# A change to a kernel

A Trainium2 kernel in raw Bass. Each change is traced through the code before it is run; then its result is given, and at the end why.

## The inputs

From the reference program:

~~~python
kernel_name = 'mk_seq_postln_d1_jaxref_r4_c0cd9e'
~~~

The reference program's inputs, by name, type and shape:

~~~text
L0_attn_x: float32 [8, 512, 256]
L0_attn_w_qkv: float32 [768, 256]
L0_attn_w_proj: float32 [256, 256]
L0_attn_q_norm_w: float32 [16]
L0_attn_k_norm_w: float32 [16]
L0_ffn_norm_weight: float32 [256]
L0_ffn_router_w: float32 [8, 256]
L0_ffn_sw1: float32 [256, 1024]
L0_ffn_sb1: float32 [1024]
L0_ffn_sw2: float32 [1024, 256]
L0_ffn_sb2: float32 [256]
L0_ffn_ew1: float32 [8, 256, 1024]
L0_ffn_eb1: float32 [8, 1024]
L0_ffn_ew2: float32 [8, 1024, 256]
L0_ffn_eb2: float32 [8, 256]
~~~

## The kernel

This version passes the check below. Parts that the changes do not touch are left out, as marked.

~~~python
from contextlib import ExitStack
import numpy as np
import concourse.bass as bass
from concourse import mybir
ALU = mybir.AluOpType
ACT = mybir.ActivationFunctionType
AX = mybir.AxisListType
F32 = mybir.dt.float32
F16 = mybir.dt.float16
BF16 = mybir.dt.bfloat16
I32 = mybir.dt.int32
U32 = mybir.dt.uint32
P = 128
NB, T, D = 8, 512, 256
NH, HD = 16, 16
NT = T // P
DC = D // P
NTOK = NB * T
NTILE = NTOK // P
ROPE_THETA = 32.0
RMS_EPS = 1e-6
LN_EPS = 1e-5
FFN_EPS = 1e-8
ATT_SCALE = HD ** -0.5
WS = 16.0
# ... lines 26 to 28 left out
NE, H = 8, 1024
HC = H // P
SHARED = NE
TT = 256
REGION = NTOK + TT
TOPK = 2
N_SHARED = NTOK // TT
N_EARLY = 6
N_LATE = N_SHARED - N_EARLY
N_ROUTED = (TOPK * NTOK) // TT + NE - 1
N_TILES = N_ROUTED + N_LATE
# ... lines 40 to 44 left out
CH = H
# ... lines 46 to 54 left out
def pair(u):
    return slice(2 * u, 2 * u + 2)
# ... lines 57 to 59 left out
NPOS = 20
# ... lines 61 to 68 left out
AV = (6, 11, 16, 21)
# ... lines 70 to 75 left out
XN_ROWS_LAST = (37, 41)
XN = (42, 48)
LG = (52,)
WEIGH = (54,)
# ... lines 80 to 85 stand in the diff
LOAD_XIN = (20,)
LOAD_XT = (-51,)
UNITS = tuple(range(NPOS))
CHUNK_AT = 6
# ... lines 90 to 92 left out
TABLE = NPOS * (NB - 1) + 57
# ... lines 94 to 104 left out
    TR: ((-33, -28, -27, -26), (7, 10, 14, 18)),
}
def position(offsets, c, i):
    if offsets in OPENING and c < 2:
# ... lines 109 to 117 stand in the diff
    return [(c, i) for i in range(len(offsets)) for c in range(NB) if position(offsets, c, i) == g]
CHUNKS = tuple(range(4 * LATE_E)) + tuple(range(4 * NE, N_CHUNKS))
N_RAW = N_CHUNKS - len(CHUNKS)
assert CHUNK_AT + (len(CHUNKS) - 1) * CHUNK_GAP <= EARLY_IN - 7 and len(CHUNKS) % 2 == 0
def rows_due(g):
    return [(c, u) for c in range(NB) for u, off in enumerate(XN_ROWS if c < NB - 2 else XN_ROWS_LAST) if NPOS * c + off == g]
def chunk_due(g):
    return [k for k in range(len(CHUNKS)) if CHUNK_AT + k * CHUNK_GAP == g]
def early_order():
    pieces = [("H", 0, 0), ("H", 0, 1)]
    for m in range(1, N_EARLY):
        pieces += [("H", m, 0), ("H", m, 1), ("O", m - 1, 0), ("O", m - 1, 1)]
    return pieces + [("O", N_EARLY - 1, 0), ("O", N_EARLY - 1, 1)]
EARLY = tuple(zip(EARLY_AT, early_order()))
assert len(EARLY_AT) == 4 * N_EARLY and list(EARLY_AT) == sorted(EARLY_AT) and N_EARLY % 2 == 0
# ... lines 133 to 136 left out
DEEP = 6
SPREAD = ("E0", "L0 E1", "L1 E2", "L2 E3", "L3 E4", "L4 E5", "L5", "L6", "L7", "L8 L9")
assert len(SPREAD) == N_LATE
JOBS = [(int(j[1:]), None) if j[0] == "E" else (N_EARLY + int(j[1:]), N_ROUTED + int(j[1:]))
        for step in SPREAD for j in step.split()]
assert sorted(t for t, _ in JOBS) == list(range(N_SHARED)) and JOBS[-1][1] == N_TILES - 1
def jobs_of(i):
    k = i - N_ROUTED
    lo = sum(len(step.split()) for step in SPREAD[:k])
    return range(lo, lo + len(SPREAD[k].split()))
# ... lines 147 to 162 left out
def bank_order():
    nth = {}
    for bank, kinds in BANKS.items():
        jobs = sorted((position(offsets, c, i), name, c, i) for name, offsets in kinds
# ... lines 167 to 172 left out
def program(nc, a, S, keep):
    with ExitStack() as ctx:
        def sb(name, shape, dt):
            return ctx.enter_context(nc.sbuf_tensor(name, shape, dt))
        def ps(name, cols):
            return ctx.enter_context(nc.psum_tensor(name, [P, cols], F32))
# ... lines 179 to 208 left out
        y0 = sb("y0", [P, NT, D], F32)
# ... lines 210 to 218 left out
        mhalf = keep["mhalf"]
# ... lines 220 to 232 left out
        mv = sb("mv", [P, NT, 2], F32)
        vv = sb("vv", [P, NT, 7], F32)
# ... lines 235 to 241 left out
        pr = sb("pr", [P, NT, 2], F32)
# ... lines 243 to 247 left out
        slots = (ps("slot0", 1024), ps("slot1", 1024))
# ... lines 249 to 252 left out
    with ExitStack() as ctx:
        def sb(name, shape, dt):
            return ctx.enter_context(nc.sbuf_tensor(name, shape, dt))
        def ps(name, cols):
            return ctx.enter_context(nc.psum_tensor(name, [P, cols], F32))
        hf = sb("hf", [P, HC, TT], F32)
        hh = sb("hh", [P, 2, 2, HC, TT], F16)
# ... lines 260 to 267 left out
        with ExitStack() as once:
            def scratch(name, shape, dt):
                return once.enter_context(nc.sbuf_tensor(name, shape, dt))
# ... lines 271 to 298 left out
        acc = [final(1).rearrange("p (j d) -> p j d", j=2) for _ in range(DEEP)]
        res = [final(1).rearrange("p (j d) -> p j d", j=2) for _ in range(DEEP)]
        ob = [final(1).rearrange("p (j d) -> p j d", j=2) for _ in range(DEEP)]
        st = sb("st", [P, DEEP, 2, 6], F32)
        mean_var = sb("mean_var", [P, DEEP, 2, 2], F32)
        var_eps = sb("var_eps", [P, DEEP, 2], F32)
# ... lines 305 to 310 stand in the diff
        ybank = [ps(f"yb{i}", 512) for i in range(2)]
        tr = [ps(f"tr{i}", 512) for i in range(2)]
        def qk_bank(c, t):
            if c == 0:
                return slots[t // 2][:, (t % 2) * 2 * D:(t % 2 + 1) * 2 * D]
# ... lines 316 to 358 left out
        with nc.Block() as block:
# ... lines 360 to 511 left out
            def _(pool):
# ... lines 513 to 540 left out
                pool.tensor_copy(xnh[:, :, :, 2 * D + 1:2 * D + 2].rearrange("p b t o -> p (b t) o"),
                                 line_i[:].unsqueeze(1).broadcast_to([P, 2 * NT, 1])).then_inc(S("tagged"), 1)
                hd2 = HD // 2
                def swap(n):
# ... lines 545 to 552 left out
                    pool.tensor_tensor(r1[:, :, :, 0:hd2], q4[:, :, :, hd2:HD],
                                       stab[:, t, :, 0:hd2].unsqueeze(2).broadcast_to([P, 2, NH, hd2]),
                                       ALU.mult).then_inc(S("swap_done"), 1)
                    pool.tensor_tensor(r1[:, :, :, hd2:HD], q4[:, :, :, 0:hd2],
                                       stab[:, t, :, hd2:HD].unsqueeze(2).broadcast_to([P, 2, NH, hd2]),
                                       ALU.mult).then_inc(S("swap_done"), 1)
# ... lines 559 to 563 left out
                def nat_twice(n):
                    pool.wait_ge(S("nat_lo"), n + 1)
                    q, k = halves_words(n)[:, 0], halves_words(n)[:, 1]
                    pool.tensor_copy(q[:, :, HD:2 * HD], q[:, :, 0:HD]).then_inc(S("nat_ready"), 1)
                    pool.tensor_copy(k[:, :, HD:2 * HD].rearrange("p h (s d) -> p h s d", s=2),
                                     k[:, :, 0:HD].rearrange("p h (s d) -> p h s d", s=2)[:, :, ::-1, :]
# ... lines 570 to 588 stand in the diff
                        if c >= 2:
                            pool.wait_ge(S(f"scattered{c % 2}"), 16 * TOPK * NT * (c // 2))
                        pool.tensor_scalar(xnh[:, c % 2, :, 2 * D], tile_f[:], float(T * c), None, ALU.add
                                           ).then_inc(S("tagged"), 1)
# ... lines 593 to 597 left out
                def known(i):
                    h, par, slot = i // 2, i % 2, i % 4
# ... lines 600 to 607 left out
                    pool.tensor_scalar(moved, second, e_all[:, i:i + 1], float(NTOK), ALU.is_equal, ALU.mult
                                       ).then_inc(S("dest_known"), 1)
                    pool.tensor_tensor(found, number, line, ALU.add).then_inc(S("dest_known"), 1)
                    pool.wait_ge(S("dest_known"), 4 * i + 2)
                    pool.tensor_tensor(found, found, moved, ALU.add).then_inc(S("dest_known"), 1)
                    pool.wait_ge(S("dest_known"), 4 * i + 3)
                    pool.tensor_copy(dest[:, slot, 0:nj], found).then_inc(S("dest_known"), 1)
                def shifted(c, u):
# ... lines 616 to 622 stand in the diff
                        nat_twice(4 * c + t)
                    for c, t in due(QN, g - 1):
                        if c >= 1:
                            nat_high(4 * c + t)
# ... lines 627 to 634 left out
                    for kind, m, q in early_due(g - 1):
                        if kind == "H" and q == 1:
                            if m == 0:
                                pool.wait_ge(S("b2s_in"), 16)
                            if m == N_EARLY - 1:
# ... lines 640 to 642 left out
                            pool.tensor_tensor(rs[:, m % 2], rs[:, m % 2], b2s[:].unsqueeze(1).broadcast_to([P, 2, D]),
                                               ALU.add).then_inc(S("e_biased"), 1)
                steps(step)
                def scatter_output(i):
                    h, par, slot = i // 2, i % 2, i % 4
# ... lines 648 to 650 left out
                    pool.wait_ge(S("y_ready"), N_EARLY + i + 1)
                    for j in range(rows_of(h, par) // P):
                        pool.indirect_dma_start(a["y_tok"], bass.IndirectOffsetOnAxis(ap=dest[:, slot, j:j + 1], axis=0),
                                                yb[:, par, j, :], None).then_inc(S(f"y_scattered{par}"), 16)
                def pre_add(k):
                    pool.wait_ge(S(f"pre_in{k % 2}"), 16 * (k // 2 + 1))
                    pool.tensor_tensor(rs[:, k % 2], rs[:, k % 2], b2s[:].unsqueeze(1).broadcast_to([P, 2, D]),
                                       ALU.add).then_inc(S("pre_added"), 1)
                def root(n):
                    slot = n % DEEP
                    pool.wait_ge(S("f_var"), 2 * n + 2)
                    pool.tensor_tensor(rstd[:, slot, :], var_eps[:, slot, :], mhalf[:], ALU.pow).then_inc(S("f_rstd"), 1)
                    pool.wait_ge(S("f_rstd"), n + 1)
                    pool.tensor_tensor(shift[:, slot, :], rstd[:, slot, :], mean_neg[:, slot, :], ALU.mult
                                       ).then_inc(S("f_shift"), 1)
                for i in range(N_ROUTED):
                    if i + 2 <= R_LAST:
                        known(i + 2)
                    scatter_output(i)
# ... lines 670 to 676 stand in the diff
                nc.scalar.preload_act_table_set("natural_log_exp_and_others")
                w = 3 * D
                act.wait_ge(S("wqkv_in"), 16)
                act.activation(wqkv[:, 0, :, 0:2 * D], stage[:, :, 0:2 * D], ACT.Copy, scale=WS).then_inc(S("w_hi"), 1)
# ... lines 681 to 683 left out
                act.activation(wqkv[:, 0, :, 2 * D:w], stage[:, :, 2 * D:w], ACT.Copy, scale=WS).then_inc(S("w_hi"), 1)
                def split_more():
                    act.activation(wproj[:, 0, :, :], stage[:, :, w:w + D], ACT.Copy, scale=WS).then_inc(S("w_hi"), 1)
                    act.activation(wrout[:, 0, :, :], stage[:, :, w + D:], ACT.Copy, scale=RS).then_inc(S("w_hi"), 1)
                act.wait_ge(S("vst_one"), 1)
                act.wait_ge(S("eps_made"), 1)
                def exps(b, p):
                    g, u = p // 5, p % 5
                    s = 4 * b + g
                    act.wait_ge(S("unit_ready"), 20 * b + p + 1)
                    if u == 0 and s >= 2:
                        act.wait_ge(S("pv_done"), s - 1)
                    pp = prob[:, g % 2]
                    slot = slots[p % 2]
                    r = slice(2 * (u // 2), 2 * (u // 2) + 2)
                    if u in (0, 2):
                        dst, src = pp[:, r, 0:512], slot[:, :].rearrange("p (x q) -> p x q", x=2)
                    elif u in (1, 3):
                        dst, src = pp[:, r, 512:1024], slot[:, :].rearrange("p (x q) -> p x q", x=2)
                    else:
                        dst = pp[:, :, 1024:PW].rearrange("p (i x) q -> p i x q", x=2)
                        src = slot[:, :].rearrange("p (x i q) -> p i x q", x=2, i=2)
                    act.activation(dst, src, ACT.Exp, scale=ATT_SCALE).then_inc(S("exp_done"), 1)
                def attended(c, g):
                    act.wait_ge(S("pv_done"), 4 * c + g + 1)
                    act.activation(raw[:, c % 2, g, :], pv_bank[:, :], ACT.Copy).then_inc(S("pv_free"), 1)
# ... lines 710 to 765 left out
                def early_step(g):
                    if g == EARLY_IN:
                        act.wait_ge(S("tk_done"), NT * NB)
                        act.wait_ge(S("v_done"), 2 * NB)
# ... lines 770 to 772 left out
                    for kind, m, q in early_relu_due(g):
                        if kind == "H":
                            early_hidden(m, q)
                            if q == 1 and m + 2 < N_EARLY:
                                early_x(m + 2)
                    for kind, m, q in early_due(g - 3):
                        if kind == "O" and q == 1:
                            if m == N_EARLY - 1:
                                act.wait_ge(S("tb"), TB_OPS)
                                load_rows(1, 0)
                            act.wait_ge(S("y_ready"), m + 1)
                            act.dma_start(a["resid"][m * TT:(m + 1) * TT, :].rearrange("(j p) d -> p j d", p=P), yb[:, m % 2]
                                          ).then_inc(S(f"y_stored{m % 2}"), 16)
                            if m + 2 < N_EARLY:
# ... lines 787 to 793 stand in the diff
                        copied(c, t)
                    for c, t in due(TR, g):
                        act.wait_ge(S("tq_done"), 4 * c + t + 1)
# ... lines 797 to 808 left out
                    for c, u in due(V, g):
# ... lines 810 to 812 left out
                        act.activation(vst[:, c % 2, pair(u), :, 0:HD],
                                       ma[:, :].rearrange("p (t h d) -> p t h d", t=2, d=HD), ACT.Copy,
                                       scale=1.0 / WS).then_inc(S("ma_free"), 1)
# ... lines 816 to 843 left out
                def hidden(h, par, late=False):
# ... lines 845 to 849 left out
                    act.wait_ge(S("y_done"), m - 1)
                    for c in range(HC):
                        if c % 2 == 0:
                            act.wait_ge(S("h_done"), m * (HC // 2) + c // 2 + 1)
                        bias = b1[:, e * HC + c:e * HC + c + 1] if late else b1[:, bass.ds(e * HC + c, 1)]
                        act.activation(hf[:, c, 0:size], hb[c // 2][:, (c % 2) * TT:(c % 2) * TT + size], ACT.Relu,
                                       bias=bias, scale=1.0 / WS).then_inc(S("relu_done"), 1)
                        if c % (HC // 2) == HC // 2 - 1:
                            cs = slice(c + 1 - HC // 2, c + 1)
                            act.wait_ge(S("relu_done"), m * HC + c + 1)
                            act.activation(hh[:, par, 0, cs, 0:size], hf[:, cs, 0:size], ACT.Copy).then_inc(S("h_hi"), 1)
                    if not isinstance(h, int) and late or isinstance(h, int) and N_ROUTED <= i + 2 < N_TILES:
                        row = (i + 2 + N_EARLY - N_ROUTED) * P
# ... lines 863 to 865 left out
                def step(h, par, i):
                    if i is None or i + 3 <= R_LAST:
                        load_rows(h + 1 + par, 1 - par)
                    hidden(h + par, 1 - par, i == R_LAST)
                def split(h, par):
                    k = h * 2 + (par + 4 * LATE_E - 2)
                    wait_apart(act, S, f"chunk_in{par}", h * 16 + 16 * (len(CHUNKS) // 2))
# ... lines 873 to 884 stand in the diff
                    if i + 1 < N_TILES:
                        hidden((i + 1) // 2, (i + 1) % 2, True)
                    if i > N_ROUTED:
                        for n in jobs_of(i - 1):
                            finish(n)
                for n in jobs_of(N_TILES - 1):
                    finish(n)
            @block.vector
            def _(dve):
                def then(ins, name, count):
                    ins.then_inc(S(name), 1)
                    dve.wait_ge(S(name), count)
# ... lines 897 to 903 left out
                def low(k, dst, lo, hi, scale):
                    dve.wait_ge(S("w_hi"), k + 1)
                    dve.scalar_tensor_tensor(dst[:, 1, :, :], stage[:, :, lo:hi], scale, dst[:, 0, :, :],
                                             ALU.mult, ALU.subtract).then_inc(S("w_lo"), 1)
# ... lines 908 to 955 left out
                    then(dve.tensor_tensor(t0, flat[1], flat[1], ALU.mult), "ry_sq", k)
                    then(dve.scalar_tensor_tensor(t1, flat[0], -0.5, t0, ALU.mult, ALU.mult), "ry_err", k)
                    then(dve.scalar_tensor_tensor(flat[2], t1, 1.5, flat[1], ALU.add, ALU.mult), "rn_done", k)
# ... lines 959 to 970 left out
                def averaged(c, t):
                    bank, free = mb, "mb_free"
# ... lines 973 to 975 left out
                    dve.tensor_tensor(an[:, t % 2, :].rearrange("p (h d) -> p h d", d=HD), o3[:, :, 0:HD],
                                      rcp[:, t, :].unsqueeze(2).broadcast_to([P, NH, HD]),
                                      ALU.mult).then_inc(S(free), 1)
                def split_attended(c, u):
                    for t in (2 * u, 2 * u + 1):
                        dve.wait_ge(S("mb_free"), NTH["nat", c, t] + 1)
                    then(dve.tensor_copy(anh[:, pair(u), 0, :], an[:]), "an_hi", 2 * c + u + 1)
                    then(dve.tensor_tensor(anh[:, pair(u), 1, :], an[:], anh[:, pair(u), 0, :], ALU.subtract),
                         "an_ready", 2 * c + u + 1)
                def added(c, u):
# ... lines 986 to 989 left out
                    dve.scalar_tensor_tensor(y0[:, pair(u), :].rearrange("p t d -> p (t d)"), mb[:, :], 1.0 / WS,
                                             xin[:, pair(u), :].rearrange("p t d -> p (t d)"),
                                             ALU.mult, ALU.add).then_inc(S("mb_free"), 1)
                    dve.wait_ge(S("mb_free"), NTH["proj", c, u] + 1)
                    for t in (2 * u, 2 * u + 1):
                        dve.bn_stats(st6[:, t, :], y0[:, t, :]).then_inc(S("y0_done"), 1)
                    for t in (2 * u, 2 * u + 1):
# ... lines 997 to 1006 stand in the diff
                        dve.wait_ge(S(f"scattered{c % 2}"), 16 * TOPK * NT * (c // 2))
                    for t in (2 * u, 2 * u + 1):
                        dve.wait_ge(S("x1_done"), 4 * c + t + 1)
                        dve.scalar_tensor_tensor(xnf[:, t % 2, :], y0[:, t, :], vv[:, t, 5:6], ffn_nw[:],
                                                 ALU.mult, ALU.mult).then_inc(S("xnf_done"), 1)
                    dve.wait_ge(S("xnf_done"), 4 * c + 2 * u + 2)
                    then(dve.tensor_copy(xnh[:, c % 2, pair(u), 0:D], xnf[:]), "xn_hi", k)
                    then(dve.tensor_tensor(xnh[:, c % 2, pair(u), D:2 * D], xnf[:], xnh[:, c % 2, pair(u), 0:D],
                                           ALU.subtract), "xn_lo", k)
                def chosen(c):
                    dve.wait_ge(S("lg_done"), c + 1)
                    then(dve.tensor_scalar(lg[:].rearrange("p t e -> p (t e)"), mc[:, 0:NT * NE], 1.0 / RS, None, ALU.mult),
# ... lines 1019 to 1030 left out
                    dve.tensor_tensor(mh[:], oh[:, :, 0, :], oh[:, :, 1, :], ALU.add).then_inc(S("mh_ready"), 1)
# ... lines 1032 to 1202 left out
                def then_apart(ins, name, count):
                    ins.then_inc(S(name), 1)
                    wait_apart(dve, S, name, count)
# ... lines 1206 to 1225 left out
                def started(n):
                    i, slot = JOBS[n][1], n % DEEP
                    dve.wait_ge(S(f"res_in{slot}"), 16 * (n // DEEP + 1))
                    if n >= DEEP:
                        dve.wait_ge(S("out_ready"), 2 * (n - DEEP + 1))
                    dve.wait_ge(S("y_done"), N_EARLY + i + 1)
                    dve.scalar_tensor_tensor(acc[slot], ybank[i % 2][:, :].rearrange("p (j d) -> p j d", j=2), 1.0 / WS,
                                             res[slot], ALU.mult, ALU.add).then_inc(S("y_ready"), 1)
                def add_routed(n, nth, base):
                    s, slot = JOBS[n][0], n % DEEP
                    dve.wait_ge(S(f"y_in{slot}"), (n // DEEP + 1) * (TOPK * 16))
                    dve.wait_ge(S(f"res_in{slot}"), 16 * (n // DEEP + 1))
                    if base is acc:
                        dve.wait_ge(S("y_ready"), N_EARLY + JOBS[n][1] + 1)
                    elif n >= DEEP:
                        dve.wait_ge(S("out_ready"), 2 * (n - DEEP + 1))
                    for k in range(TOPK):
                        for j in range(2):
                            col = s * 2 * TOPK + j * TOPK + k
                            dve.scalar_tensor_tensor(acc[slot][:, j, :], yk[slot][:, k, j, :], keep["weights"][:, col:col + 1],
                                                     (base if k == 0 else acc)[slot][:, j, :],
                                                     ALU.mult, ALU.add).then_inc(S("weighted"), 1)
                        dve.wait_ge(S("weighted"), nth * 4 + 2 + 2 * k)
                    dve.sem_inc(S("routed_added"), 1)
                def finish_add(n):
                    i, slot = JOBS[n][1], n % DEEP
                    dve.wait_ge(S("y_done"), N_EARLY + i + 1)
# ... lines 1253 to 1258 stand in the diff
                        dve.bn_stats(st[:, slot, j, :], acc[slot][:, j, :]).then_inc(S("f_st"), 1)
                    for j in range(2):
                        wait_apart(dve, S, "f_st", n * 2 + 1 + j)
                        dve.bn_aggr(mean_var[:, slot, j, :], st[:, slot, j, :]).then_inc(S("f_mv"), 1)
                    dve.wait_ge(S("f_mv"), n * 2 + 2)
                    dve.tensor_scalar(mean_neg[:, slot, :], mean_var[:, slot, :, 0], -1.0, None, ALU.mult
                                      ).then_inc(S("f_var"), 1)
                    dve.tensor_scalar(var_eps[:, slot, :], mean_var[:, slot, :, 1], LN_EPS, None, ALU.add).then_inc(S("f_var"), 1)
                def step(h, par, i):
                    if i is None or i + 2 <= R_LAST:
# ... lines 1269 to 1273 left out
                def split(h, par):
                    k = h * 2 + (par + 4 * LATE_E - 2)
                    wait_apart(dve, S, "chunk_hi", h * 2 + (par + len(CHUNKS) - 1))
                    dve.scalar_tensor_tensor(split_w(k, 1), raw_w(k), WS, split_w(k, 0), ALU.mult, ALU.subtract
# ... lines 1278 to 1326 stand in the diff
                        last = pe.matmul(out, ident_b[:], mask_b[:, 0:diag[0], :], start=False, stop=True, skip_group_check=True)
                    last.then_inc(S("unit_ready"), 1)
                def attended(c, g):
                    s = 4 * c + g
                    pe.wait_ge(S("exp_done"), 5 * (s + 1))
                    if g == 0:
                        pe.wait_ge(S("ma_free"), NTH["v", c, 1] + 1)
                    if s >= 1:
                        pe.wait_ge(S("pv_free"), NTH["av", c, g])
                    for j in range(NT):
                        for r in range(4):
                            last = pe.matmul(pv_bank[32 * r:32 * r + 32, P * j:T],
                                             vst[:, c % 2, j, 4 * g + r, :],
                                             prob[:, g % 2, r, SEG[j]:SEG[j] + T - P * j],
                                             start=(j == 0), stop=(j == NT - 1), skip_group_check=True)
                    last.then_inc(S("pv_done"), 1)
                def product(out, c, t, cols):
                    for n, (x, y, k) in enumerate(sorted(pieces) if c == 0 else pieces):
# ... lines 1345 to 1348 left out
                        last = pe.matmul(out, xTh[:, c % 2, x, k, P * t:P * t + P], wqkv[:, y, k, cols],
                                         start=(n == 0), stop=(n == len(pieces) - 1))
                    return last
                def stacked(c, t):
# ... lines 1353 to 1355 left out
                    for i in range(8):
                        last = pe.transpose(ma[:, 64 * i:64 * i + 64].bitcast(F16),
# ... lines 1358 to 1361 left out
                    for i in range(8):
                        last = pe.transpose(mc[:, 64 * i:64 * i + 64].bitcast(F16),
                                            halves(n)[:, 1, 2 * i:2 * i + 2, :].rearrange("p h d -> p (h d)"), ident_h[:])
                    last.then_inc(S("tk_done"), 1)
                def rows_turned(bank, rows, u):
                    for j in range(2):
                        for k in range(4):
                            i = 64 * (4 * j + k)
                            last = pe.transpose(bank[:, i:i + 64].bitcast(F16),
                                                rows[:, 2 * u + j, P * k:P * k + P], ident_h[:])
                    return last
                def counted():
                    pe.wait_ge(S("msum_done"), NB + 1)
                    pe.wait_ge(S("mc_free"), NTH["rank", NB - 1, 0] + 1)
                    for s in range(NT):
                        last = pe.matmul(mc[:, 64:64 + NE], ones_h[:], msum[:, s, :], start=(s == 0), stop=(s == NT - 1))
                    last.then_inc(S("counted"), 1)
                PIECES = ((0, 0), (0, 1), (1, 0))
                def early_hidden(m, q):
# ... lines 1381 to 1385 left out
                    for hc in range(q * HC // 2, (q + 1) * HC // 2):
# ... lines 1387 to 1389 left out
                        for c in range(DC):
                            for x, w in PIECES:
                                col = c * 2 * CH + w * CH + hc * P
                                last = pe.matmul(hb[hc // 2][:, (hc % 2) * TT:(hc % 2) * TT + TT],
# ... lines 1394 to 1398 left out
                def turn_rows(h, par):
# ... lines 1400 to 1407 left out
                    for k in range(4):
                        for j in range(rows_of(h, par) // P):
                            c = (2 * k + j) * 64
                            last = pe.transpose(tr[par][:, c:c + 64].bitcast(F16), xg[:, par, j, P * k:P * k + P], ident[:])
                    last.then_inc(S("tr_done"), 1)
                def early_output(m, j):
                    if j == 0:
                        pe.wait_ge(S("h_lo"), 2 * (m + 1))
                        if m >= 2:
                            pe.wait_ge(S("y_ready"), m - 1)
                        elif m == 0:
                            pe.wait_ge(S("pv_free"), NTH["av", NB - 1, 3] + 1)
                        else:
                            pe.wait_ge(S("ma_free"), NTH["v", NB - 1, 1] + 1)
                    n = 0
                    for hc in range(HC):
                        for x, w in PIECES:
                            col = (DC + hc * D // CH) * 2 * CH + w * CH + hc * D % CH
                            last = pe.matmul(ybank[m % 2][:, j * D:(j + 1) * D], hh[:, m % 2, x, hc, P * j:P * j + P],
                                             wts_s[:, col:col + D], start=(n == 0), stop=(n == 3 * HC - 1))
                            n += 1
                    if j == 1:
                        last.then_inc(S("y_done"), 1)
                def step(g):
                    for c, p in due(UNITS, g):
# ... lines 1433 to 1441 stand in the diff
                        if c >= 1:
                            pe.wait_ge(S("xT_lo"), c + NT)
                            if c >= 2 or t >= 2:
                                pe.wait_ge(S("ma_free"), NTH["qk", c, t])
                        product(qk_bank(c, t), c, t, slice(0, 2 * D)).then_inc(S("qk_done"), 1)
                    for c, u in due(V, g):
                        pe.wait_ge(S("ma_free"), NTH["v", c, u])
                        pe.wait_ge(S("w_hi"), 2)
                        for j in range(2):
                            last = product(ma[:, j * D:(j + 1) * D], c, 2 * u + j, slice(2 * D, 3 * D))
                        last.then_inc(S("v_done"), 1)
                    for c, t in due(NAT, g):
# ... lines 1454 to 1456 left out
                        for q in range(4):
                            last = pe.transpose(mb[:, P * q:P * q + P], raw[:, c % 2, q, P * t:P * t + P], ident_f[:])
                        last.then_inc(S("nat_done"), 1)
# ... lines 1460 to 1463 left out
                    for c, u in due(PROJ, g):
# ... lines 1465 to 1467 left out
                        for j in range(2):
                            for n, (x, y, k) in enumerate(pieces):
                                last = pe.matmul(mb[:, j * D:(j + 1) * D], aT[:, u, j, x * DC + k, :], wproj[:, y, k, :],
                                                 start=(n == 0), stop=(n == len(pieces) - 1))
                        last.then_inc(S("proj_done"), 1)
# ... lines 1473 to 1476 left out
                    for c, _ in due(LG, g):
                        pe.wait_ge(S("mc_free"), max(NTH["lg", c, 0], NTH["xn", c, 1] + 1))
                        four = [(x, y, k) for k in range(DC) for x in range(2) for y in range(2)]
                        for t in range(NT):
                            for n, (x, y, k) in enumerate(four):
                                last = pe.matmul(mc[:, t * NE:(t + 1) * NE], xnT[:, t // 2, x * DC + k, t % 2, :], wrout[:, y, k, :],
                                                 start=(n == 0), stop=(n == len(four) - 1))
                        last.then_inc(S("lg_done"), 1)
                    for c, _ in due(RANK, g):
# ... lines 1486 to 1492 left out
                                      start=False, stop=False, skip_group_check=True)
                        for i in range(NT):
                            last = pe.matmul(mc[:, 0:NT * NE].rearrange("p (t e) -> p t e", e=NE), ones_h[:],
# ... lines 1496 to 1501 stand in the diff
                        else:
                            if m == N_EARLY - 1 and q == 1:
                                turn_rows(0, 0)
# ... lines 1505 to 1507 left out
                            if m == N_EARLY - 1 and q == 1:
# ... lines 1509 to 1512 left out
                def weights(e, chunk, w, col, n):
                    if e is None:
                        return wts_s[:, chunk * 2 * CH + w * CH + col:chunk * 2 * CH + w * CH + col + n]
                    return wts[:, bass.ds(e * EW + (chunk * 2 * CH + w * CH + col), n)]
# ... lines 1517 to 1519 left out
                def hidden_product(h, par, e, k):
                    hc, n = divmod(k, DC * len(PIECES))
                    c, (x, w) = n // len(PIECES), PIECES[n % len(PIECES)]
                    size = rows_of(h, par)
                    if hc % 2 == 0 and n == 0:
                        pe.wait_ge(S("relu_done"), (N_EARLY + h * 2 + par - 1) * HC + hc + 2)
                    ins = pe.matmul(hb[hc // 2][:, (hc % 2) * TT:(hc % 2) * TT + size],
                                    weights(e, c, w, hc * P, P), xgT[:, par, x * DC + c, 0:size],
                                    start=(n == 0), stop=(n == DC * len(PIECES) - 1))
                    if hc % 2 and n == DC * len(PIECES) - 1:
                        ins.then_inc(S("h_done"), 1)
                def output_product(h, par, e, k):
                    i = h * 2 + par
                    j, n = divmod(k, HC * len(PIECES))
                    hc, (x, w) = n // len(PIECES), PIECES[n % len(PIECES)]
                    if k == 0:
                        pe.wait_ge(S("h_lo"), (N_EARLY + i) * 2 + 1)
                        pe.wait_ge(S("y_ready"), N_EARLY + i - 1)
                    if j == 0 and n == HC // 2 * len(PIECES):
                        pe.wait_ge(S("h_lo"), (N_EARLY + i + 1) * 2)
                    ins = pe.matmul(ybank[par][:, j * D:(j + 1) * D], hh[:, par, x, hc, P * j:P * j + P],
                                    weights(e, DC + hc * D // CH, w, hc * D % CH, D),
# ... lines 1542 to 1547 stand in the diff
                        e = None
                        pe.wait_ge(S(f"x_in{par}"), (h - first(par) + N_EARLY // 2 + 1) * 16)
                    else:
                        e = expert_of(i)
# ... lines 1552 to 1555 left out
                def output(h, par, e):
                    for k in range(rows_of(h, par) // P * HC * len(PIECES)):
                        output_product(h, par, e, k)
                def addresses(e_in, e_out, hc, n_out):
                    for c in range(DC):
                        for w in range(2):
                            pe.lower_ap(weights(e_in, c, w, hc * P, P), for_matmul_weights=True)
# ... lines 1563 to 1600 left out
def layer(nc, a):
    with ExitStack() as ctx:
        named = {}
        def S(name):
            if name not in named:
                named[name] = ctx.enter_context(nc.semaphore(name))
            return named[name]
        keep = {
            "slots": ctx.enter_context(nc.sbuf_tensor("keep_slots", [P, 2 * NTILE], F32)),
            "weights": ctx.enter_context(nc.sbuf_tensor("keep_weights", [P, 2 * NTILE], F32)),
            "msum": ctx.enter_context(nc.sbuf_tensor("keep_msum", [P, NT, NE], F16)),
            "tab": ctx.enter_context(nc.sbuf_tensor("keep_tab", [1, 2, N_ROUTED], I32)),
            "ends": ctx.enter_context(nc.sbuf_tensor("keep_ends", [1, NE], I32)),
            "mhalf": ctx.enter_context(nc.sbuf_tensor("keep_mhalf", [P, 2], F32)),
            "ident": ctx.enter_context(nc.sbuf_tensor("keep_ident", [P, P], F16)),
# ... lines 1616 to 1651 left out
~~~

## The check

Each version is built for the chip and then run in the instruction-level simulator with its race detector on. The run must end, and the outputs must be finite and agree with the reference within bounds. A version can fail by a data race, a semaphore race, a deadlock, NaN or inf, wrong values, a read of memory that it has not written, or a refusal by the build. The simulator fills memory that was never written with NaN and refuses most reads of bytes that still belong to an earlier tile. The race detector takes semaphore waits and drains, with what follows from them, as order. Queue order serves between TensorE's matmuls and transposes, except in the row-tile case below; on another engine it does not order a compute instruction's write after an earlier compute instruction's read, whatever the distance. It also counts as data races, when nothing orders them, two engines on one PSUM bank and 32-partition quadrant, reads included; two matmuls from different row tiles of one tiling mode into one bank and quadrant; and two Pool instructions in which different Q7 cores both read or both write the same 16 partitions, the cores being counted from each operand's start partition. A wait on an engine's compute instruction covers its earlier compute instructions. Most reads of SBUF or PSUM bytes last written under another tensor's name are refused, padding included.

## Change 1, to the kernel above

~~~diff
--- before.py
+++ after.py
@@ -80,6 +80,8 @@
 RANK = (56,)
 SCATTER = (58, 59, 61, 63)
 SCATTER_2 = (64, 66, 67, 68)
+SPACED = (58, 60, 62, 66)
+SPACED_2 = (67, 68, 70, 72)
 STORE = (39, 43)
 STORE_XT = (43, 49)
 SPLIT_X = (-33,)
@@ -109,9 +111,9 @@
         return OPENING[offsets][c][i]
     return NPOS * c + offsets[i]
 def dispatch_position(c, t, k):
-    if k == 0:
-        return NPOS * c + SCATTER[t]
-    return NPOS * c + (SCATTER_2[t] if c < NB - 1 else SCATTER[-1])
+    if c >= NB - 2:
+        return NPOS * c + (SCATTER[t] if k == 0 else SCATTER_2[t] if c < NB - 1 else SCATTER[-1])
+    return NPOS * c + (SPACED if k == 0 else SPACED_2)[t]
 DISPATCHED = sorted(((c, t, k) for c in range(NB) for t in range(len(SCATTER)) for k in range(TOPK)),
                     key=lambda job: (dispatch_position(*job), job[0], job[2], job[1]))
 def due(offsets, g):
@@ -305,6 +307,9 @@
         rstd = sb("rstd_f", [P, DEEP, 2], F32)
         shift = sb("shift_f", [P, DEEP, 2], F32)
         mean_neg = sb("mean_neg_f", [P, DEEP, 2], F32)
+        root_ln = sb("root_ln", [P, 2], F32)
+        root_0 = sb("root_0", [P, 2], F32)
+        root_nt = sb("root_nt", [P, 2, 2], F32)
         tab = keep["tab"]
         ident = keep["ident"]
         hb = [ps(f"hb{i}", 512) for i in range(4)]
@@ -570,19 +575,13 @@
                                      ).then_inc(S("nat_ready"), 1)
                 def norms(c, u):
                     k = 2 * c + u + 1
-                    v = [vv[:, pair(u), i] for i in range(6)]
                     pool.wait_ge(S("var_ready"), k)
-                    pool.tensor_tensor(v[1], v[0], mhalf[:], ALU.pow).then_inc(S("norm_steps"), 1)
-                    pool.wait_ge(S("norm_steps"), 4 * k - 3)
+                    pool.tensor_tensor(vv[:, pair(u), 4:6], vv[:, pair(u), 0:2],
+                                       mhalf[:].unsqueeze(1).broadcast_to([P, 2, 2]), ALU.pow).then_inc(S("norms_ready"), 1)
+                    pool.wait_ge(S("norms_ready"), k)
                     pool.wait_ge(S("mean_neg"), k)
-                    pool.tensor_tensor(vv[:, pair(u), 6], v[1], mv[:, pair(u), 0], ALU.mult).then_inc(S("shift_made"), 1)
-                    pool.tensor_tensor(v[2], v[1], v[1], ALU.mult).then_inc(S("norm_steps"), 1)
-                    pool.wait_ge(S("norm_steps"), 4 * k - 2)
-                    pool.tensor_tensor(v[3], v[2], mv[:, pair(u), 1], ALU.mult).then_inc(S("norm_steps"), 1)
-                    pool.wait_ge(S("norm_steps"), 4 * k - 1)
-                    pool.tensor_scalar(v[4], v[3], FFN_EPS, None, ALU.add).then_inc(S("norm_steps"), 1)
-                    pool.wait_ge(S("norm_steps"), 4 * k)
-                    pool.tensor_tensor(v[5], v[4], mhalf[:], ALU.pow).then_inc(S("norms_ready"), 1)
+                    pool.tensor_tensor(vv[:, pair(u), 6], vv[:, pair(u), 4], mv[:, pair(u), 0], ALU.mult
+                                       ).then_inc(S("shift_made"), 1)
                 def scatter(c, t, k):
                     if k == 0 and t == 0:
                         pool.wait_ge(S("slots_ready"), c + 1)
@@ -616,7 +615,7 @@
                     for t in (2 * u, 2 * u + 1):
                         pool.wait_ge(S("norms_ready"), 2 * c + u + 1)
                         pool.wait_ge(S("shift_made"), 2 * c + u + 1)
-                        pool.tensor_scalar(y0[:, t, :], y0[:, t, :], vv[:, t, 1:2], vv[:, t, 6:7], ALU.mult, ALU.add
+                        pool.tensor_scalar(y0[:, t, :], y0[:, t, :], vv[:, t, 4:5], vv[:, t, 6:7], ALU.mult, ALU.add
                                            ).then_inc(S("x1_done"), 1)
                 def step(g):
                     for c, t in due(QN, g - 3):
@@ -670,7 +669,7 @@
                     if i % 4 == 3:
                         pre_add(i // 4)
                 pre_add(N_LATE - 1)
-                for n in range(N_SHARED):
+                for n in range(N_SHARED - 1):
                     root(n)
             @block.scalar
             def _(act):
@@ -787,7 +786,9 @@
                                 early_rest(m + 2)
                 def step(g):
                     for c, p in due(UNITS, g):
-                        exps(c, p)
+                        if p % 2 == 0:
+                            exps(c, p)
+                            exps(c, p + 1)
                     for c, i in due(AV, g - 1):
                         attended(c, i)
                     for c, t in due(QK, g):
@@ -873,12 +874,20 @@
                     wait_apart(act, S, "chunk_lo", h * 2 + (par + len(CHUNKS) - 2))
                     act.activation(split_w(k, 0), raw_w(k), ACT.Copy, scale=WS).then_inc(S("chunk_hi"), 1)
                 routed_split(act, step, split)
+                def last_root():
+                    slot = (N_SHARED - 1) % DEEP
+                    act.wait_ge(S("f_var"), 2 * N_SHARED - 1)
+                    act.activation(root_ln[:], var_eps[:, slot, :], ACT.Ln).then_inc(S("ln_done"), 1)
+                    act.wait_ge(S("ln_done"), 2 * NB + 1)
+                    act.activation(root_0[:], root_ln[:], ACT.Exp, scale=-0.5).then_inc(S("ry_ready"), 1)
                 def finish(n):
                     slot = n % DEEP
+                    if n == N_SHARED - 1:
+                        last_root()
                     act.wait_ge(S("f_shift"), n + 1)
                     if n >= DEEP:
                         act.wait_ge(S(f"out_stored{slot}"), 16 * (n // DEEP))
-                    for j in range(2):
+                    for j in range(2 if n < N_SHARED - 1 else 1):
                         act.activation(ob[slot][:, j, :], acc[slot][:, j, :], ACT.Identity, bias=shift[:, slot, j:j + 1],
                                        scale=rstd[:, slot, j:j + 1]).then_inc(S("out_ready"), 1)
                 for i in range(N_ROUTED, N_TILES):
@@ -997,10 +1006,17 @@
                         dve.wait_ge(S("y0_done"), 4 * c + t + 1)
                         dve.bn_aggr(mv[:, t, :], st6[:, t, :]).then_inc(S("mv_done"), 1)
                     dve.wait_ge(S("mv_done"), 4 * c + 2 * u + 2)
+                    k = 2 * c + u + 1
                     dve.tensor_scalar(vv[:, pair(u), 0], mv[:, pair(u), 1], LN_EPS, None, ALU.add
-                                      ).then_inc(S("var_ready"), 1)
+                                      ).then_inc(S("var_steps"), 1)
                     dve.tensor_scalar(mv[:, pair(u), 0], mv[:, pair(u), 0], -1.0, None, ALU.mult
                                       ).then_inc(S("mean_neg"), 1)
+                    dve.wait_ge(S("var_steps"), 3 * k - 2)
+                    then(dve.reciprocal(vv[:, pair(u), 2], vv[:, pair(u), 0]), "var_steps", 3 * k - 1)
+                    then(dve.tensor_tensor(vv[:, pair(u), 3], vv[:, pair(u), 2], mv[:, pair(u), 1], ALU.mult),
+                         "var_steps", 3 * k)
+                    dve.tensor_scalar(vv[:, pair(u), 1], vv[:, pair(u), 3], FFN_EPS, None, ALU.add
+                                      ).then_inc(S("var_ready"), 1)
                 def normalised(c, u):
                     k = 2 * c + u + 1
                     if c >= 2:
@@ -1253,6 +1269,24 @@
                     flat = acc[slot].rearrange("p j d -> p (j d)")
                     then_apart(dve.scalar_tensor_tensor(flat, ybank[i % 2][:, :], 1.0 / WS, flat, ALU.mult, ALU.add),
                                "y_ready", N_EARLY + i + 1)
+                def last_half(j):
+                    n = N_SHARED - 1
+                    i, slot = JOBS[n][1], n % DEEP
+                    if j == 0:
+                        dve.wait_ge(S("y_half"), 1)
+                    else:
+                        dve.wait_ge(S("y_done"), N_EARLY + i + 1)
+                    then_apart(dve.scalar_tensor_tensor(acc[slot][:, j, :], ybank[i % 2][:, j * D:(j + 1) * D], 1.0 / WS,
+                                                        acc[slot][:, j, :], ALU.mult, ALU.add), "y_ready", N_EARLY + i + 1 + j)
+                    then_apart(dve.bn_stats(st[:, slot, j, :], acc[slot][:, j, :]), "f_st", n * 2 + 1 + j)
+                    dve.bn_aggr(mean_var[:, slot, j, :], st[:, slot, j, :]).then_inc(S("f_mv"), 1)
+                def last_moments():
+                    n = N_SHARED - 1
+                    slot = n % DEEP
+                    dve.wait_ge(S("f_mv"), n * 2 + 2)
+                    dve.tensor_scalar(var_eps[:, slot, :], mean_var[:, slot, :, 1], LN_EPS, None, ALU.add).then_inc(S("f_var"), 1)
+                    dve.tensor_scalar(mean_neg[:, slot, :], mean_var[:, slot, :, 0], -1.0, None, ALU.mult
+                                      ).then_inc(S("f_var"), 1)
                 def measured(n):
                     slot = n % DEEP
                     for j in range(2):
@@ -1278,49 +1312,73 @@
                                              ).then_inc(S("experts_in"), 4)
                     wait_apart(dve, S, "experts_in", h * 8 + (4 * par + 16 * LATE_E - 4))
                     dve.sem_inc(S("chunk_lo"), 1)
+                def last_refined():
+                    slot = (N_SHARED - 1) % DEEP
+                    dve.wait_ge(S("ry_ready"), 2 * NB + 1)
+                    then(dve.tensor_tensor(root_nt[:, 0], root_0[:], root_0[:], ALU.mult), "ry_sq", 2 * NB + 1)
+                    then(dve.scalar_tensor_tensor(root_nt[:, 1], var_eps[:, slot, :], -0.5, root_nt[:, 0],
+                                                  ALU.mult, ALU.mult), "ry_err", 2 * NB + 1)
+                    then(dve.scalar_tensor_tensor(rstd[:, slot, :], root_nt[:, 1], 1.5, root_0[:], ALU.add, ALU.mult),
+                         "rn_done", 2 * NB + 1)
+                    dve.wait_ge(S("f_shift"), N_SHARED - 1)
+                    then(dve.tensor_tensor(shift[:, slot, :], rstd[:, slot, :], mean_neg[:, slot, :], ALU.mult),
+                         "f_shift", N_SHARED)
+                    dve.wait_ge(S(f"out_stored{slot}"), 16 * ((N_SHARED - 1) // DEEP))
+                    dve.tensor_scalar(ob[slot][:, 1, :], acc[slot][:, 1, :], rstd[:, slot, 1:2], shift[:, slot, 1:2],
+                                      ALU.mult, ALU.add).then_inc(S("out_ready"), 1)
                 routed_split(dve, step, split)
+                last = N_SHARED - 1
                 for i in range(N_ROUTED, N_TILES):
-                    last = N_SHARED - 1
-                    if i + 1 == N_TILES - 1:
-                        add_routed(last, last - len(jobs_of(i)) - len(jobs_of(i + 1)) + 1, res)
+                    if i + 3 == N_TILES:
+                        add_routed(last - 1, last - 3, res)
+                    if i + 2 == N_TILES:
+                        add_routed(last, last - 1, res)
                     if i + 1 < N_TILES:
                         split_hidden((i + 1) // 2, (i + 1) % 2)
                     for n in jobs_of(i):
-                        if n != last:
-                            add_routed(n, n + (i + 1 >= N_TILES - 1), acc if JOBS[n][1] is not None else res)
-                        else:
-                            finish_add(n)
+                        if n == last:
+                            last_half(0)
+                            last_half(1)
+                            last_moments()
+                            continue
+                        if n < last - 1:
+                            add_routed(n, n + (i + 3 >= N_TILES) + (i + 2 >= N_TILES), acc if JOBS[n][1] is not None else res)
                         measured(n)
-                    if i < N_TILES - 1:
+                    if i + 2 == N_TILES:
+                        finish_add(last - 1)
+                    elif i + 1 < N_TILES:
                         started(job_of(i))
+                last_refined()
             @block.tensor
             def _(pe):
                 pe.wait_ge(S("w_hi"), 1)
                 pe.wait_ge(S("xT_hi"), 1)
                 pe.wait_ge(S("const_ready"), 2)
                 pieces = [(x, y, c) for c in range(DC) for x, y in ((0, 0), (0, 1), (1, 0))]
+                def blocks(p):
+                    g, u = p // 5, p % 5
+                    if u in (0, 2):
+                        return [(2 * g + u // 2, 0, 0)], (1, slice(0, P))
+                    if u in (1, 3):
+                        return [(2 * g + u // 2, 3, 0), (2 * g + u // 2, 1, P)], (2, slice(0, 2 * P))
+                    return [(2 * g, 2, 0), (2 * g + 1, 2, 256)], (2, slice(0, 512))
                 def scores(b, p):
-                    g, u = p // 5, p % 5
                     par = b % 2
                     i = 20 * b + p
                     if i >= 2:
                         pe.wait_ge(S("exp_done"), i - 1)
                     slot = slots[p % 2]
-                    if u in (0, 2):
-                        jobs, diag = [(2 * g + u // 2, 0, 0)], (1, slice(0, P))
-                    elif u in (1, 3):
-                        jobs, diag = [(2 * g + u // 2, 3, 0), (2 * g + u // 2, 1, P)], (2, slice(0, 2 * P))
-                    else:
-                        jobs, diag = [(2 * g, 2, 0), (2 * g + 1, 2, 256)], (2, slice(0, 512))
-                    for n, (pr, j, col) in enumerate(jobs):
+                    for n, (pr, j, col) in enumerate(blocks(p)[0]):
                         for x in range(2):
                             rows = slice(64 * x, 64 * x + 64)
                             pe.matmul(slot[:, 512 * x + col:512 * x + col + T - P * j],
                                       stk[rows, par, 1, pr, P * j:P * j + P],
                                       stk[rows, par, 0, pr, P * j:T], start=(n == 0), stop=False, skip_group_check=True)
+                def masked(p):
+                    slot, diag = slots[p % 2], blocks(p)[1]
                     for x in range(2):
                         out = slot[:, 512 * x:512 * x + 512][:, diag[1]]
-                        if u == 4:
+                        if p % 5 == 4:
                             out = out.rearrange("p (i q) -> p i q", i=2)[:, :, 0:P]
                         else:
                             out = out.rearrange("p (i q) -> p i q", q=P)
@@ -1433,9 +1491,11 @@
                         if p == 0:
                             pe.wait_ge(S("ma_free"), NTH["tq", c, NT - 1] + 1)
                             pe.wait_ge(S("mc_free"), NTH["tk", c, NT - 1] + 1)
-                        scores(c, p)
-                    for c, i in due(AV, g):
-                        attended(c, i)
+                        if p % 2 == 0:
+                            for k in (p, p + 1):
+                                scores(c, k)
+                            for k in (p, p + 1):
+                                masked(k)
                     for c, t in due(TR, g):
                         stacked(c, t)
                     for c, t in due(QK, g):
@@ -1496,6 +1556,8 @@
                                              msum[:, i, :].unsqueeze(1).broadcast_to([P, NT, NE]),
                                              start=False, stop=(i == NT - 1), skip_group_check=True)
                         last.then_inc(S("rank_done"), 1)
+                    for c, i in due(AV, g):
+                        attended(c, i)
                     for kind, m, q in early_due(g):
                         if kind == "H":
                             early_hidden(m, q)
@@ -1542,6 +1604,8 @@
                                     start=(n == 0), stop=(n == HC * len(PIECES) - 1))
                     if (j + 1) * P == rows_of(h, par) and n == HC * len(PIECES) - 1:
                         ins.then_inc(S("y_done"), 1)
+                    elif isinstance(h, int) and i == N_TILES - 1 and n == HC * len(PIECES) - 1:
+                        ins.then_inc(S("y_half"), 1)
                 def hidden(h, par, late=False):
                     i = h * 2 + par
                     if late:
~~~

### Trace

1. The hunks in order.
 - SPACED and SPACED_2 give new scatter positions for c < NB - 2.
 - New SBUF tensors are root_ln, root_0 and root_nt.
 - `norms` on Pool becomes one `pow` over vv columns 0:2 into 4:6; `shifted` reads column 4.
 - Pool's `root` stops before the last job.
 - ACT does exps in pairs and gains `last_root`; `finish` of the last job does only j = 0.
 - DVE `added` computes columns 2, 3 and 1 under `var_steps`.
 - DVE gains `last_half`, `last_moments`, `last_refined`, and a new order of add_routed calls.
 - PE splits `scores` from `masked`, works in pairs and moves `attended` later in the step.
 - PE increments a new `y_half` after the first half of the last tile.

2. Scatter positions. Chunk 5 ends at 100 + 72 = 172 and chunk 6 starts at 120 + 58 = 178, so chunks do not interleave. `normalised` for chunk c sits near 20c + 42, and chunk c - 2 ends at 20c + 32. Its wait of `16 * TOPK * NT * (c // 2)` on `scattered` therefore never precedes the issue of the scatters it counts.

3. Norm arithmetic. DVE writes vv0 = var + LN_EPS, vv2 = 1/vv0, vv3 = vv2 * var, vv1 = vv3 + FFN_EPS. Pool's `pow` then gives vv4 = vv0^-0.5 and vv5 = vv1^-0.5, the former v[1] and v[5]. Column 4 feeds `shifted` and column 5 still feeds `normalised`. For k = 1, `var_steps` goes 1 (waited as 3k - 2), 2, 3; for k = 2 it goes 4, 5, 6. `var_ready` rides on the last DVE write, so it covers both inputs.
 Can the next chunk overwrite vv4 while `shifted` reads it? `normalised` waits `x1_done`, DVE later raises `var_ready`, and Pool waits on that before its next `pow`. The chain orders the write.

4. Pairs of units. At p = 6, scores(6) waits exp_done 20b + 5 and scores(7) waits 20b + 6; ACT supplies units 0..5 by its step 4. exps(5), group 1, waits pv_done >= 4b, which is AV 3 of the previous chunk at position 1 of this one. exps(15) waits pv_done >= 4b + 2, AV 1 at position 11, while ACT runs it at 14. AV 1 itself needs units 0..9, done at ACT step 8. No cycle shows. The two slots have separate banks, and masks still follow the scores of their own slot in PE order.

5. The count in add_routed. JOBS is E0, L0, E1, L1, E2, L2, E3, L3, E4, L4, E5, L5, L6, L7, L8, L9, numbered 0..15. At i = N_TILES - 3, jobs 0..11 are done; job 14 is taken with nth = last - 3 = 12, then job 12 with 12 + 1 = 13. At N_TILES - 2, job 15 has nth 14 and job 13 has 13 + 2 = 15. Each `weighted` wait meets its own increments.
 Job 14 waits out_ready 18, that is jobs 0..8. Job 8 belongs to step 4, and ACT finishes it during step 5 after the hidden part of step 6, which DVE has already fed. The gather lines are left out.

6. Tail semaphores. N_SHARED = 16. `last_moments` raises f_var to 31 on var_eps, then 32 on mean_neg; ACT waits 31, and the DVE order makes var_eps the 31st. `last_refined` waits f_shift >= 15 before making it 16.
 Can DVE's out_ready increment stand in for finish(14)'s at a wait for 30? DVE first waits ry_ready 17, raised by ACT in finish(15), after finish(14) on ACT; that covers the earlier ones. The earlier totals of ln_done and ry_ready are in omitted lines.

7. The last tile's output. `ybank = [ps(f"yb{i}", 512) ...]` is 512 fp32 columns, 2 KiB, exactly one bank per partition. PE writes half j at `ybank[par][:, j * D:(j + 1) * D]`: j = 0 takes columns 0..255 and j = 1 takes 256..511 of the same bank, on all 128 partitions. HC = 8 and there are three PIECES, so each half is 24 matmuls: k = 0..23 for j = 0, k = 24..47 for j = 1.
 At k = 23, `(j + 1) * P` is 128 against 256 rows, so the `elif` raises `y_half`. At k = 47, `y_done` is raised.

8. DVE's side. `last_half(0)` does `dve.wait_ge(S("y_half"), 1)` and then reads `ybank[i % 2][:, 0:D]`. Does anything hold PE's k = 24..47 back until this read ends? In `output_product` the waits stand under `k == 0` and under `j == 0 and n == 12`; j = 1 has none. The `k == 0` wait is y_ready N_EARLY + i - 1, for tile i - 2, not the increment that follows this read. `output` walks k straight through, and the diff adds no other PE wait.
 In the other direction, might DVE already be later than y_done? Before this read it has waited for tile N_TILES - 2's y_done in `finish_add(last - 1)`, plus earlier conditions; none stands for k = 47 of the last tile. The wait on `y_done` comes only in `last_half(1)`.

9. So DVE's read of columns 0..255 is unordered with 24 PE writes to columns 256..511 in the same bank and the same four quadrants. Disjoint columns do not help: the Trainium skill's PSUM page says a TensorE write against a VectorE read in one bank and quadrant collides even at disjoint columns, and that the guard must be by bank and quadrant. The former whole-bank read after `y_done` had no such overlap.

10. Remaining: the three new tensors hold 2 + 2 + 4 fp32 per partition, 32 bytes, and each is written before it is read (root_ln under ln_done, root_0 under ry_ready, root_nt under ry_sq and ry_err). Reciprocal on VectorE and Ln/Exp from the loaded natural_log_exp set are legal.

11. Weighing: scores, norms and the counts close on the printed lines. The unordered bank access of step 8 is present on every schedule, since no wait links the two sides. The forecast is a data race reported on the last tile's ybank, between DVE's first-half read and PE's second-half matmuls.

Verdict before the run: it fails with a data race (chance of passing: 4 in 100).

### Result

The version failed with a data race.

~~~text
PsumBankConflict: PSUM bank conflict (core 0): DVE READ(yb0) and the earlier PE WRITE(yb0) both use PSUM bank 4, partitions 0-31, and nothing orders them: the earlier instruction is PE instruction #8536 and engine DVE is only synchronized with PE instructions through #8513.
Prior Instruction I-19170 :  PE Matmult out=[dt.float32@yb0_set+256:[[512, 128], [1, 256]]] in=[dt.float16@wts_s_set+7936:[[8192, 128], [1, 256]], dt.float16@hh_set+1920:[[8192, 128], [1, 128]]] start_tensor_calc=False stop_tensor_calc=False tile_size=(128, 128) tile_position=(0, 0) 
Current Instruction I-8075 : DVE TensorScalarPtr wait:S[y_half]>=1 out=[dt.float32@wts_set+7680:[[32768, 128], [1, 256]]] in=[dt.float32@yb0_set:[[512, 128], [1, 256]], 0.0625, dt.float32@wts_set+7680:[[32768, 128], [1, 256]]] op0=AluOpType.mult reverse0=False op1=AluOpType.add reverse1=False apply_transpose=False is_tensor_scalar_addr=False is_scalar_tensor_tensor=True is_tensor_tensor_scan=False negate_second_output=False  update:S[y_ready]++1
~~~

## Trying a fix

Steps 8 and 9 found this: DVE's read of yb0 after `y_half` (PE #8513) is unordered with PE #8536, the second half at yb0+256. The halves need separate banks; the other `ybank` suffices once tile N_TILES - 2's read is waited for.

~~~diff
--- before.py
+++ after.py
@@ -1277,5 +1277,5 @@
                     else:
                         dve.wait_ge(S("y_done"), N_EARLY + i + 1)
-                    then_apart(dve.scalar_tensor_tensor(acc[slot][:, j, :], ybank[i % 2][:, j * D:(j + 1) * D], 1.0 / WS,
+                    then_apart(dve.scalar_tensor_tensor(acc[slot][:, j, :], ybank[(i + j) % 2][:, j * D:(j + 1) * D], 1.0 / WS,
                                                         acc[slot][:, j, :], ALU.mult, ALU.add), "y_ready", N_EARLY + i + 1 + j)
                     then_apart(dve.bn_stats(st[:, slot, j, :], acc[slot][:, j, :]), "f_st", n * 2 + 1 + j)
@@ -1598,7 +1598,12 @@
                         pe.wait_ge(S("h_lo"), (N_EARLY + i) * 2 + 1)
                         pe.wait_ge(S("y_ready"), N_EARLY + i - 1)
+                    bank = par
+                    if isinstance(h, int) and i == N_TILES - 1 and j == 1:
+                        bank = 1 - par
+                        if n == 0:
+                            pe.wait_ge(S("y_ready"), N_EARLY + i)
                     if j == 0 and n == HC // 2 * len(PIECES):
                         pe.wait_ge(S("h_lo"), (N_EARLY + i + 1) * 2)
-                    ins = pe.matmul(ybank[par][:, j * D:(j + 1) * D], hh[:, par, x, hc, P * j:P * j + P],
+                    ins = pe.matmul(ybank[bank][:, j * D:(j + 1) * D], hh[:, par, x, hc, P * j:P * j + P],
                                     weights(e, DC + hc * D // CH, w, hc * D % CH, D),
                                     start=(n == 0), stop=(n == HC * len(PIECES) - 1))
~~~

The first half stays in yb0 and the second goes to yb1, so the early read shares no bank with PE's writes. The new wait, `N_EARLY + i`, is reached by `finish_add(last - 1)`, which precedes `last_half(0)` on DVE, so no cycle appears. `y_done` still guards the second read, and no PSUM is added. The remaining risk is a later tail fault, such as the counts of `ln_done` or `out_ready` in left-out lines, hidden by the first stop. Chance of passing: 82 in 100.

The patched version passed the check.

The passing run confirms that separate banks for the last tile's halves clear the conflict, in the simulator; the patched version was not run on a chip. It cures the fault and keeps the early read. It adds one ordering: PE's second half now waits for DVE's read of tile N_TILES - 2. `hb[0]`, likely idle once the last tile's hidden values are split, may be another place; that was not tried. No hunk was tested alone.

## Why change 1 failed

PSUM must be guarded by bank and 32-partition quadrant, disjoint columns included, as the Trainium skill's PSUM page has it. Before the change `finish_add` took the last tile, and its wait for `y_done` came before its read of the whole bank. By that page an overlap on a chip raises `PSUM_COLLISION` and mostly returns wrong read data, so a chip is exposed too (not run).

The trace in hindsight. The forecast was right, and steps 7 to 9 decided it.

A slip without effect on the verdict: step 1 puts column 1 under `var_steps`, but that write raises `var_ready`, as step 3 has it.

Step 2's "near 20c + 42" for `normalised` is partly a guess, since its DVE call is left out. Step 5 leaves the gather lines open, and step 6 the earlier totals of `ln_done` and `ry_ready`. The patched version keeps those parts and passed the same check, which settles these doubts for the simulator only.

To carry over. When a change lets one engine access PSUM while another may still be accessing it, reads included, check whether both touch the same bank and 32-partition quadrant, and whether a wait orders the two accesses, one way or the other; disjoint columns give no protection.
